# A change to a kernel

A Trainium2 kernel in Tile. Each change is traced through the code before it is run; then its result is given, and at the end why.

## The inputs

From the reference program:

~~~python
kernel_name = 'mk_conv_attn_hybrid_d2_conv_nhwc256_362c03'
~~~

The reference program's inputs, by name, type and shape:

~~~text
x: float32 [1, 64, 64, 256]
L0_conv_W1: float32 [256, 256, 1, 1]
L0_conv_W3: float32 [256, 256, 3, 3]
L0_conv_W5: float32 [256, 256, 5, 5]
L0_conv_Wdw: float32 [768, 1, 3, 3]
L0_conv_Wproj: float32 [256, 256, 1, 1]
L0_conv_temperature: float32 [8, 1, 1]
L1_attn_in_proj_w: float32 [2, 1024, 256]
L1_attn_conv_w: float32 [2, 512, 4]
L1_attn_conv_b: float32 [2, 512]
L1_attn_x_proj_w: float32 [2, 48, 512]
L1_attn_dt_proj_w: float32 [2, 512, 16]
L1_attn_dt_proj_b: float32 [2, 512]
L1_attn_A_log: float32 [2, 512, 16]
L1_attn_Dp: float32 [2, 512]
L1_attn_out_proj_w: float32 [2, 256, 512]
L1_attn_ln_g: float32 [256]
L1_attn_ln_b: float32 [256]
L1_attn_w1: float32 [512, 256]
L1_attn_b1: float32 [512]
L1_attn_w2: float32 [256, 512]
L1_attn_b2: float32 [256]
L1_ffn_Wr: float32 [256, 8]
L1_ffn_br: float32 [8]
L1_ffn_W1: float32 [8, 256, 512]
L1_ffn_b1: float32 [8, 512]
L1_ffn_W2: float32 [8, 512, 256]
L1_ffn_b2: float32 [8, 256]
L1_ffn_gamma: float32 [256]
L1_ffn_beta: float32 [256]
~~~

## The kernel

This version passes the check below. Parts that the changes do not touch are left out, as marked.

~~~python
from contextlib import ExitStack
import concourse.bass as bass
import concourse.tile as tile
from concourse import mybir
from concourse._compat import with_exitstack
from concourse.masks import make_identity
FP = mybir.dt.float32
BF = mybir.dt.bfloat16
I32 = mybir.dt.int32
U32 = mybir.dt.uint32
AF = mybir.ActivationFunctionType
ALU = mybir.AluOpType
AX = mybir.AxisListType
PSUM = bass.MemoryType.PSUM
DRAM = bass.MemoryType.DRAM
P = 128
H = W = 64
NT = H * W
C = 256
CT = C // P
N = 512
NCH = NT // N
NB = NT // P
ROWS = N // W
NE = 8
FF = 512
FT = FF // P
DI = 512
ET = DI // P
DS = 16
DR = 16
SQ = DS // 4
CAPACITY = 640.0
SAFE = 40.0
EXPERT_ROW = 2 * FF + 4 * C + FT + CT
ORDERED = {getattr(mybir.EngineType, e) for e in ("PE", "Activation", "DVE", "Pool", "SP")}
_FIELDS = [("wdw", 54), ("temp", 2)]
# ... lines 38 to 40 left out
COLS = {}
# ... lines 42 to 45 left out
NCOLS = _at
def step(gen, n=1):
    for _ in range(n):
        if gen is None or next(gen, StopIteration) is StopIteration:
            return False
    return True
def drain(gen):
    while step(gen):
        pass
class Ctx:
    def __init__(self, tc, pool, rows, small):
# ... lines 57 to 59 left out
        self.small = pool.tile([P, NCOLS], FP, name="small")
        nc.sync.dma_start(out=self.small, in_=small)
        self.ident = pool.tile([P, P], FP, name="ident")
        make_identity(nc, self.ident)
        self.mean_mat = pool.tile([P, P], FP, name="mean_mat")
        nc.vector.memset(self.mean_mat, 1.0 / C)
        self.eps = pool.tile([P, 1], FP, name="eps")
        nc.vector.memset(self.eps, 1e-5)
        self.minus_half = pool.tile([P, N // P], FP, name="minus_half")
        nc.vector.memset(self.minus_half, -0.5)
        self.sel = pool.tile([P, 32], FP, name="sel")
        nc.vector.tensor_reduce(self.sel, self.ident.rearrange("p (a b) -> p a b", b=4), AX.X, ALU.add)
    def col(self, name, i=0, n=1):
        a = COLS[name][0] + i
        return self.small[:, a : a + n]
def layer_norm(cx, pool, new_psum, src, dst, mul=None, rest=0):
    nc = cx.nc
    ps = new_psum()
    for t in range(CT):
        nc.tensor.matmul(ps, cx.mean_mat, src[:, t, :], start=t == 0, stop=t == CT - 1)
    yield "DVE"
    xc = pool.tile([P, CT, N], FP, name="ln_xc", tag="ln_xc", bufs=1)
    nc.vector.tensor_tensor(xc, src, ps[:, None, :].to_broadcast([P, CT, N]), ALU.subtract)
    yield "ACT"
    nc.scalar.activation(dst, xc, AF.Square)
    yield "PE"
    ps = new_psum()
    for t in range(CT):
        nc.tensor.matmul(ps, cx.mean_mat, dst[:, t, :], start=t == 0, stop=t == CT - 1)
    yield "ACT"
    rstd = pool.tile([P, N], FP, name="ln_rstd", tag="ln_rstd", bufs=1)
    nc.scalar.activation(rstd[0:1, :], ps[0:1, :], AF.Identity, bias=cx.eps[0:1, :])
    row = cx.rows.tile([1, N], FP, name="ln_row", tag="ln_row", bufs=2)
    nc.sync.dma_start(out=row, in_=rstd[0:1, :])
    few = pool.tile([P, N // P], FP, name="ln_few", tag="ln_few", bufs=1)
    nc.sync.dma_start(out=few, in_=row.rearrange("o (p j) -> (o p) j", p=P))
    for at in range(1 + rest):
        yield "POOL" if at == rest else "DMA"
    nc.gpsimd.tensor_tensor(few, few, cx.minus_half, ALU.pow)
    inv = cx.rows.tile([1, N], FP, name="ln_inv", tag="ln_inv", bufs=2)
    nc.sync.dma_start(out=inv.rearrange("o (p j) -> (o p) j", p=P), in_=few)
    nc.sync.dma_start(out=rstd, in_=inv.to_broadcast([P, N]))
    for at in range(1 + rest):
        yield "POOL" if at == rest else "DMA"
    (mul or nc.vector).tensor_tensor(dst, xc, rstd[:, None, :].to_broadcast([P, CT, N]), ALU.mult)
    yield "ACT"
def conv_phase(cx, xT, w1, w3, w5, temp, qd, kd, vd, uk, uv):
    nc, tc = cx.nc, cx.tc
    HR = 32
    LAG = 24
    TX = W // 4
    with ExitStack() as ctx:
        one = ctx.enter_context(tc.tile_pool(name="a_one", bufs=1))
        up = ctx.enter_context(tc.tile_pool(name="a_u", bufs=3))
        rp = ctx.enter_context(tc.tile_pool(name="a_r", bufs=1))
        tp = ctx.enter_context(tc.tile_pool(name="a_t", bufs=6))
        accp = ctx.enter_context(tc.tile_pool(name="a_acc", bufs=3))
        pcv = ctx.enter_context(tc.tile_pool(name="a_pcv", bufs=4, space=PSUM))
        pms = ctx.enter_context(tc.tile_pool(name="a_pms", bufs=1, space=PSUM))
        place = [one.tile([P, 36 * CT * TX], FP, name=f"v{i}") for i in range(9)]
# ... lines 120 to 124 left out
        xpad = one.tile([P, H + 4, CT, 4, TX + 1], FP, name="xpad")
# ... lines 126 to 129 left out
        pads = [one.tile([P, HR + 10, 6, TX], FP, name=f"pad{i}") for i in range(2)]
# ... lines 131 to 133 left out
        edges = {k: one.tile([P, 9, 6, TX], FP, name=f"edge{i}") for i, k in enumerate((0, 1, "q"))}
        out_t = one.tile([P, 4 * N], FP, name="out_t")
        wq = one.tile([P, CT, C], FP, name="wq")
        for t in range(CT):
            nc.sync.dma_start(out=wq[:, t, :], in_=w1[t, 0, :, 0, :])
        heads = one.tile([P, 32], FP, name="heads")
        pick = one.tile([P, P], FP, name="pick")
# ... lines 141 to 148 left out
        first_of = one.tile([P, 32], FP, name="first_of")
# ... lines 150 to 152 left out
        rep = one.tile([P, 4], FP, name="rep")
# ... lines 154 to 159 left out
        for t in range(CT):
            x = tp.tile([P, 4, 32], FP, name="px", tag="t")
# ... lines 162 to 164 left out
            y = one.tile([P, 4, 32], FP, name=f"px{t}")
            nc.vector.tensor_tensor(y, x, first_of[:, None, :].to_broadcast([P, 4, 32]), ALU.mult)
            ps = pms.tile([P, N], FP, name="ps", tag=f"ps{t}")
            nc.tensor.transpose(ps[:, 0:P], y.rearrange("p a b -> p (a b)"), cx.ident)
            pq = one.tile([P, P], FP, name=f"pick_q{t}")
            nc.vector.tensor_copy(pq, ps[:, 0:P])
            pick_q.append(pq)
        wdw = one.tile([P, 54], FP, name="wdw_s")
        for kind, f in ((0, 1.0), (1, -1.0 / 6.0), (2, -2.0 / 9.0)):
            nc.vector.tensor_scalar(wdw[:, 18 * kind : 18 * kind + 18], cx.col("wdw", 18 * kind, 18), f, None, ALU.mult)
        KS = {"k": 3, "v": 5}
        PTS = {"k": (1, 2, 3, 4, 0, 5), "v": (1, 2, 3, 4, 5, 6, 0, 7)}
        RAW = {"k": w3, "v": w5}
        UD = {"k": uk, "v": uv}
        def madd(out, x, f, y):
            nc.vector.scalar_tensor_tensor(out, x, f, y, ALU.mult, ALU.add)
        def plus(out, x, y, op=ALU.add):
            nc.vector.tensor_tensor(out, x, y, op)
        def load_raw(kind, co, dy, pool=rp, tag="wr"):
            n = KS[kind]
            r = pool.tile([P, 5, C], FP, name="wr", tag=tag)
            nc.gpsimd.dma_start(out=r[:, 0:n, :], in_=RAW[kind][co, :, :, dy, :].rearrange("x p c -> p x c"))
            return r
        def weights(kind, co, dy, r):
            s = tp.tile([P, 2, C], FP, name="wx", tag="t")
            x, y = s[:, 0, :], s[:, 1, :]
            w = [r[:, i, :] for i in range(KS[kind])]
            def pair(i):
                o = tp.tile([P, 2, C], FP, name="wo", tag="t")
                return o, lambda: [
                    nc.gpsimd.dma_start(out=UD[kind][co][i + v - 1][:, dy, :], in_=o[:, v, :]) for v in range(2)
                ]
# ... lines 197 to 229 left out
            def at_place(i):
                return place[i][:, 0 : n * CT * TX].rearrange("p (r j) -> p r j", j=TX)
            def stand(i, s):
                V[kind, half, i] = place[s].rearrange("p (r t j) -> p r t j", t=CT, j=TX)
                where[kind, half, i] = s
# ... lines 235 to 308 left out
        at = {"load": 0, "job": 0, "used": 0}
        def feed(depth=3):
            while at["job"] < len(jobs):
                while at["load"] < min(at["job"] + 3, len(jobs)):
                    (kind, half, t), i = jobs[at["load"]]
                    if kind != "q":
                        if (kind, t) not in ready:
                            break
                        u = us[at["load"]] = up.tile([P, 5, C], FP, name="u", tag="u")
# ... lines 318 to 327 left out
                ps = ms[n] = pcv.tile([P, N], FP, name="cv", tag="cv")
# ... lines 329 to 344 left out
        def product():
            feed()
            while at["used"] not in ms:
                assert step_fill()
                feed()
            n = at["used"]
            at["used"] += 1
            (kind, half, t), i = jobs[n]
            if kind != "q" and t == CT - 1:
                free.append(where.pop((kind, half, i)))
            return ms.pop(n)
        def rows4(x):
            return x.rearrange("p (r j) -> p r j", j=TX)
        def transform_out(kind, pad, r0):
            p, q, r, m = [rows4(out_t[:, N * i : N * i + N]) for i in range(4)]
            y = [pad[:, r0 : r0 + HR, 1 + i, :] for i in range(4)]
            def pair(a, b):
                one_, two = product(), product()
                c = tp.tile([P, N], FP, name="c", tag="t")
                nc.scalar.copy(c, two)
                plus(a, rows4(one_), rows4(c))
                plus(b, rows4(one_), rows4(c), ALU.subtract)
# ... lines 367 to 383 left out
        def sides(pad, r0):
            nc.scalar.copy(pad[:, r0 : r0 + HR, 0, 1:TX], pad[:, r0 : r0 + HR, 4, 0 : TX - 1])
            nc.scalar.copy(pad[:, r0 : r0 + HR, 5, 0 : TX - 1], pad[:, r0 : r0 + HR, 1, 1:TX])
        def depthwise(kind, half, t, pad):
            row0, n = (LAG, H - LAG) if half else (0, LAG)
            ch = {"q": 0, "k": CT, "v": 2 * CT}[kind] + t
            dst = accp.tile([P, (H - LAG) * W], FP, name="acc", tag="acc")
            def piece(b, tap):
                dy, dx = divmod(tap, 3)
                m = n // 2
                return (
                    dst[:, m * W * b : m * W * (b + 1)].rearrange("p (h w) -> p h w", w=W),
                    pad[:, m * b + dy : m * b + dy + m, dx : dx + 4, :].rearrange("p h s j -> p h (s j)"),
                    wdw[:, 9 * ch + tap : 9 * ch + tap + 1],
                )
# ... lines 399 to 413 left out
        def norm_sums():
            chunks = rows_left[:3]
            del rows_left[:3]
            busy[:] = chunks
            if not chunks:
                return
            ps = pms.tile([P, N], FP, name="ps", tag="ps0")
            for j, (a, _, _, _) in enumerate(chunks):
                sq = tp.tile([P, N], FP, name="sq", tag="t")
                nc.scalar.activation(sq, a, AF.Square)
                nc.tensor.matmul(ps[32 * j : 32 * j + 32, :], heads, sq, start=True, stop=True)
            later(lambda: norm_inverse(chunks, ps))
        def norm_inverse(chunks, ps):
            n = 32 * len(chunks)
            rn = rp.tile([P, N], FP, name="rn", tag="rn")
            nc.vector.tensor_scalar(rn[0:n, :], ps[0:n, :], 1e-24, None, ALU.max)
            nc.scalar.activation(rn[0:n, :], rn[0:n, :], AF.Sqrt)
            nc.vector.reciprocal(rn[0:n, :], rn[0:n, :])
            back = []
            for j, (_, kind, t, _) in enumerate(chunks):
                back.append(pms.tile([P, N], FP, name="ps", tag=f"ps{j}"))
                r = slice(32 * j, 32 * j + 32)
                nc.tensor.matmul(back[j], (pick_q[t] if kind == "q" else pick)[r, :], rn[r, :], start=True, stop=True)
            later(lambda: norm_apply(chunks, back))
        def norm_apply(chunks, back):
            for (a, kind, t, c), ps in zip(chunks, back):
                plus(a, a, ps, ALU.mult)
                if kind == "q":
                    s = tp.tile([P, N], FP, name="qo", tag="t")
                    nc.scalar.copy(
                        s.rearrange("p (h j r) -> p h r j", j=TX, r=4), a.rearrange("p (h r j) -> p h r j", r=4, j=TX)
                    )
                    a = s
                nc.gpsimd.dma_start(out=(qd if kind == "q" else kd)[t][:, N * c : N * c + N], in_=a)
            norm_sums()
        def turn(acc, t, at0, b0, n):
            for g in range(b0, b0 + n, 4):
                m = min(4, b0 + n - g)
                ps = pms.tile([P, 4, P], FP, name="tr", tag="tr")
                for i in range(m):
                    nc.tensor.transpose(ps[:, i, :], acc[:, P * (g + i) : P * (g + i + 1)], cx.ident)
                s = tp.tile([P, 4, P], FP, name="vs", tag="t")
                nc.scalar.copy(s[:, 0:m, :], ps[:, 0:m, :])
                nc.gpsimd.dma_start(out=vd[t][:, at0 + g : at0 + g + m, :], in_=s[:, 0:m, :])
        rows_left, busy, events, clock = [], [], [], [0]
        def later(f, lag=1):
            events.append((clock[0] + lag, f))
        def tick():
            clock[0] += 1
            due = [f for n, f in events if n <= clock[0]]
            events[:] = [(n, f) for n, f in events if n > clock[0]]
            for f in due:
                f()
        with tc.manual_schedule(engines=ORDERED):
            raw = [load_raw("k", 0, dy, accp, "acc") for dy in range(2)] + [load_raw("k", 0, 2)]
            mv = one.tile([P, CT, 2], FP, name="mv")
            stats = one.tile([P, CT, NCH, 6], FP, name="stats")
# ... lines 471 to 474 left out
            gmat = one.tile([P, P], FP, name="gmat")
            nc.sync.dma_start(out=gmat, in_=cx.gmat_in)
            gmean = one.tile([P, CT], FP, name="gmean")
            grstd = one.tile([P, CT], FP, name="grstd")
            gbias = one.tile([P, CT], FP, name="gbias")
            ps = pms.tile([P, N], FP, name="ps", tag="ps0")
# ... lines 481 to 483 left out
            dm = one.tile([P, CT], FP, name="dm")
# ... lines 485 to 487 left out
            ps = pms.tile([P, N], FP, name="ps", tag="ps1")
# ... lines 489 to 515 left out
            def all_weights(pieces):
                r = load_raw(*pieces[0])
                for n, p in enumerate(pieces):
                    yield from (True for _ in weights(*p, r))
                    if n + 1 < len(pieces):
                        r = load_raw(*pieces[n + 1])
                    if p[2] == KS[p[0]] - 1:
                        ready.add(p[0:2])
# ... lines 524 to 553 left out
                    def evacuate():
                        for i in range(4):
                            r = r0 + 16 * (i // 2)
                            nc.scalar.copy(
                                pad[:, r : r + 16, 1 + 2 * (i % 2) : 3 + 2 * (i % 2), :],
                                product().rearrange("p (h s j) -> p h s j", s=2, j=TX),
                            )
                        sides(pad, r0)
                        yield
# ... lines 563 to 583 left out
    def __init__(self, t, oT):
        self.t, self.oT = t, oT
def attention_phase(cx, xT, wproj, qd, kd, vd, x1d, ud):
    nc, tc = cx.nc, cx.tc
    with ExitStack() as ctx:
        one = ctx.enter_context(tc.tile_pool(name="b_one", bufs=1))
        qp = ctx.enter_context(tc.tile_pool(name="b_q", bufs=2))
        ep = ctx.enter_context(tc.tile_pool(name="b_e", bufs=10))
        sp = ctx.enter_context(tc.tile_pool(name="b_s", bufs=6))
        sm = ctx.enter_context(tc.tile_pool(name="b_sm", bufs=2))
        op = ctx.enter_context(tc.tile_pool(name="b_o", bufs=2))
        tl = ctx.enter_context(tc.tile_pool(name="b_tl", bufs=1))
        psc = ctx.enter_context(tc.tile_pool(name="b_psc", bufs=3, space=PSUM))
        pav = ctx.enter_context(tc.tile_pool(name="b_pav", bufs=1, space=PSUM))
        wpj = one.tile([P, CT, C], FP, name="wpj")
        nc.sync.dma_start(out=wpj, in_=wproj)
        ones = one.tile([P, 32], FP, name="ones")
        nc.vector.memset(ones, 1.0)
        kS = one.tile([P, CT, NT], FP, name="kS")
        vT = one.tile([P, NB, C], FP, name="vT")
        def load_kv(t):
            for b in range(0, NB, 8):
                nc.sync.dma_start(out=kS[:, t, P * b : P * b + 8 * P], in_=kd[t][:, P * b : P * b + 8 * P])
                nc.sync.dma_start(out=vT[:, b : b + 8, P * t : P * t + P], in_=vd[t][:, b : b + 8, :])
        def pair():
            return psc.tile([P, 2, N], FP, name="sc", tag="sc")
        def load_q(c):
            q_t = qp.tile([P, CT, N], FP, name="q", tag="q")
            for t in range(CT):
                nc.sync.dma_start(out=q_t[:, t, :], in_=qd[t][:, N * c : N * c + N])
            return q_t
        def project(c, oT):
            xr = tl.tile([P, CT, N], FP, name="xr", tag="xr")
# ... lines 617 to 626 left out
            x1 = tl.tile([P, CT, N], FP, name="x1", tag="x1")
# ... lines 628 to 630 left out
            u = tl.tile([P, CT, N], FP, name="u", tag="u")
# ... lines 632 to 634 left out
        def add(xs, ys):
            out = []
            for x, y in zip(xs, ys):
                out.append(sp.tile([P, 2, N], FP, name="s", tag="s"))
                nc.vector.tensor_tensor(out[-1], x, y, ALU.add)
            return out
        def weigh(g, kb, es):
            t = g.t
            for h in range(4):
                nc.tensor.matmul(
                    g.av[32 * h : 32 * h + 32, :], vT[:, kb, P * t + 32 * h : P * t + 32 * h + 32],
                    es[h // 2][:, h % 2, :], start=kb == 0, stop=kb == NB - 1,
                )
            if kb == NB - 1:
                g.o = sm.tile([P, N], FP, name="o", tag="o")
                nc.scalar.copy(g.o, g.av)
        def sum_up(g, kb, ss):
            if kb == 3:
                g.den = pav.tile([P, N], FP, name="den", tag="den")
            for h in range(4):
                nc.tensor.matmul(
                    g.den[32 * h : 32 * h + 32, :], ones, ss[h // 2][:, h % 2, :],
                    start=kb == 3, stop=kb == NB - 1,
                )
            if kb == NB - 1:
                rs = sm.tile([P, N], FP, name="rs", tag="rs")
                nc.vector.reciprocal(rs, g.den)
                nc.vector.tensor_tensor(g.oT[:, g.t, :], g.o, rs, ALU.mult)
# ... lines 663 to 666 left out
        for c in range(NCH):
# ... lines 668 to 670 left out
            oT = op.tile([P, CT, N], FP, name="oT", tag="oT")
            for t in range(CT):
                g, four = Group(t, oT), []
                for kb in range(NB):
# ... lines 675 to 682 left out
                    for i in range(2):
                        e = ep.tile([P, 2, N], FP, name="e", tag="e")
# ... lines 685 to 688 left out
                    if kb == 0:
                        g.av = pav.tile([P, N], FP, name="av", tag="av")
# ... lines 691 to 709 left out
def general_attention_phase(cx, xT, wproj, over, qs, qd, kd, vd, md, x1d, ud):
    nc, tc = cx.nc, cx.tc
    with tc.tile_pool(name="g_q", bufs=2) as pool:
        for t in range(CT):
            q_t = pool.tile([P, NT], FP, name="q", tag="q")
# ... lines 715 to 717 left out
    with ExitStack() as ctx:
        one = ctx.enter_context(tc.tile_pool(name="g_one", bufs=1))
        kbp = ctx.enter_context(tc.tile_pool(name="g_kb", bufs=1))
        ep = ctx.enter_context(tc.tile_pool(name="g_e", bufs=4))
        sm = ctx.enter_context(tc.tile_pool(name="g_sm", bufs=2))
        tl = ctx.enter_context(tc.tile_pool(name="g_tl", bufs=1))
        psc = ctx.enter_context(tc.tile_pool(name="g_psc", bufs=2, space=PSUM))
        pav = ctx.enter_context(tc.tile_pool(name="g_pav", bufs=2, space=PSUM))
        pmx = ctx.enter_context(tc.tile_pool(name="g_pmx", bufs=1, space=PSUM))
        wpj = one.tile([P, CT, C], FP, name="wpj")
        nc.sync.dma_start(out=wpj, in_=wproj)
        oT = one.tile([P, CT, NT], FP, name="oT")
        vT = one.tile([P, NB, C], FP, name="vT")
        for t in range(CT):
            nc.sync.dma_start(out=vT[:, :, P * t : P * t + P], in_=vd[t])
        kz = [one.tile([P, NT], FP, name=f"kz{i}") for i in range(2)]
        va = [one.tile([P, NB, 2, 64], FP, name=f"va{i}") for i in range(2)]
        qx = [one.tile([P, 2, N], FP, name=f"qx{i}") for i in range(3)]
        qb = [one.tile([P, 2, N], BF, name=f"qb{i}") for i in range(3)]
# ... lines 737 to 744 left out
        def rows(p, h):
            r = 64 * (p % 2) + 32 * h
            return slice(r, r + 32)
        def load_pair(p):
            i = p % 2
            for h in range(2):
                nc.sync.dma_start(out=kz[i][64 * h : 64 * h + 32, :], in_=kd[p // 2][rows(p, h), :])
            nc.gpsimd.tensor_copy(
                va[i][:, :, :, 0:32], vT[:, :, 64 * p : 64 * p + 64].rearrange("p b (h c) -> p b h c", h=2)
            )
        def maxima(p):
            load_pair(p)
            kb16 = kbp.tile([P, NT], BF, name="kb16", tag="kb16")
            nc.gpsimd.tensor_copy(kb16, kz[p % 2])
            nmx = sm.tile([P, 2, NB], FP, name="nmx", tag="nmx")
            def load_q(c):
                for h in range(2):
                    nc.gpsimd.dma_start(
                        out=qb[c % 3][64 * h : 64 * h + 32, h, :], in_=qd[p // 2][rows(p, h), N * c : N * c + N]
                    )
            load_q(0)
            for b in range(NB):
                if b % 4 == 0 and b // 4 + 1 < NCH:
                    load_q(b // 4 + 1)
                part = sm.tile([P, 2, NCH], FP, name="part", tag="part")
                for kc in range(NCH):
                    ps = pmx.tile([P, 2, N], FP, name="mx", tag="mx")
# ... lines 772 to 780 left out
            ps = pmx.tile([P, 2, N], FP, name="mx", tag="mx")
            nc.tensor.transpose(ps[0:64, 0, 0:P], nmx.rearrange("p h b -> p (h b)"), cx.ident)
            nmT = sm.tile([64, P], FP, name="nmT", tag="nmT")
# ... lines 784 to 786 left out
        def project(c):
            xr = tl.tile([P, CT, N], FP, name="xr", tag="xr")
            nc.sync.dma_start(out=xr, in_=xT[:, N * c : N * c + N].rearrange("(t p) n -> p t n", p=P))
            yield
            ps = pmx.tile([P, 2, N], FP, name="mx", tag="mx")
# ... lines 792 to 798 left out
            x1 = tl.tile([P, CT, N], FP, name="x1", tag="x1")
# ... lines 800 to 802 left out
            u = tl.tile([P, CT, N], FP, name="u", tag="u")
            yield from layer_norm(cx, tl, lambda: pmx.tile([P, 2, N], FP, name="mx", tag="mx")[:, 0, :], x1, u)
            nc.sync.dma_start(out=ud[c], in_=u)
            yield
        def load_qx(p, c):
            q_t = qx[c % 3]
            for h in range(2):
                nc.sync.dma_start(
                    out=q_t[64 * h : 64 * h + 32, h, :], in_=qd[p // 2][rows(p, h), N * c : N * c + N]
                )
                nc.sync.dma_start(
                    out=q_t[64 * h + 32 : 64 * h + 33, h, :],
                    in_=md[p].rearrange("(h r) c -> h (r c)", h=2)[h : h + 1, N * c : N * c + N],
                )
        drain(maxima(0))
        behind = None
        for p in range(4):
# ... lines 820 to 823 left out
            for c in range(NCH):
# ... lines 825 to 827 left out
                av = pav.tile([P, N], FP, name="av", tag="av")
                def weigh(kb, e):
                    for h in range(2):
                        nc.tensor.matmul(
                            av[64 * h : 64 * h + 64, :], va_p[:, kb, h, :], e[:, h, :],
                            start=kb == 0, stop=kb == NB - 1,
                        )
                last = None
                for kb in range(NB):
                    ps = psc.tile([P, 2, N], FP, name="sc", tag="sc")
# ... lines 838 to 841 left out
                    e = ep.tile([P, 2, N], FP, name="e", tag="e")
# ... lines 843 to 848 left out
                rs = sm.tile([P, N], FP, name="rs", tag="rs")
# ... lines 850 to 859 left out
def mamba_phase(cx, w_in, w_x, w_dt, w_out, w1, w2, x1d, ud, bcd, dtd, x2d, u2d, usum):
    nc, tc = cx.nc, cx.tc
    with ExitStack() as ctx:
        one = ctx.enter_context(tc.tile_pool(name="c_one", bufs=1))
        pr = ctx.enter_context(tc.tile_pool(name="c_pr", bufs=2))
        sp = ctx.enter_context(tc.tile_pool(name="c_sp", bufs=1))
        bcp = ctx.enter_context(tc.tile_pool(name="c_bc", bufs=5))
        dtp = ctx.enter_context(tc.tile_pool(name="c_dt", bufs=3))
        up = ctx.enter_context(tc.tile_pool(name="c_u", bufs=3))
        hp = ctx.enter_context(tc.tile_pool(name="c_h", bufs=4))
        ip = ctx.enter_context(tc.tile_pool(name="c_i", bufs=2))
        tl = ctx.enter_context(tc.tile_pool(name="c_tl", bufs=1))
        pda = ctx.enter_context(tc.tile_pool(name="c_pda", bufs=2, space=PSUM))
        py = ctx.enter_context(tc.tile_pool(name="c_py", bufs=1, space=PSUM))
        pmm = ctx.enter_context(tc.tile_pool(name="c_pmm", bufs=2, space=PSUM))
        ptl = ctx.enter_context(tc.tile_pool(name="c_ptl", bufs=1, space=PSUM))
        win, wx, wout, aneg, halo, state, taps = [], [], [], [], [], [], []
        halos = one.tile([P, 2, ET, 3], FP, name="halos")
        nc.vector.memset(halos, 0.0)
        odd = one.tile([P, 2], FP, name="odd")
# ... lines 880 to 882 left out
        for d in range(2):
# ... lines 884 to 886 left out
            ):
                t_ = one.tile(shape, FP, name=f"{nm}{d}")
                nc.sync.dma_start(out=t_, in_=src[d])
                lst.append(t_)
            a = one.tile([P, ET * DS], FP, name=f"aneg{d}")
            nc.scalar.activation(a, cx.col(f"alog{d}", 0, ET * DS), AF.Exp)
            nc.vector.tensor_scalar(a, a, -1.0, -1e-30, ALU.mult, ALU.min)
            aneg.append(a)
            halo.append(halos[:, d])
            st = one.tile([P, DI // 32, SQ], FP, name=f"state{d}")
            nc.vector.memset(st, 0.0)
            state.append(st)
            tp = one.tile([P, ET * 4, P], FP, name=f"taps{d}")
            for j in range(ET * 4):
                nc.vector.tensor_scalar(tp[:, j, :], cx.ident, cx.col(f"convw{d}", j), None, ALU.mult)
            taps.append(tp)
        wdt = one.tile([32 + DR, DI], FP, name="wdt")
        for d in range(2):
            nc.sync.dma_start(out=wdt[32 * d : 32 * d + DR, :], in_=w_dt[d])
        w1s = one.tile([P, CT, 2 * C], FP, name="w1s")
        nc.sync.dma_start(out=w1s, in_=w1)
        w2s = one.tile([P, FT, C], FP, name="w2s")
        nc.sync.dma_start(out=w2s, in_=w2)
        skip = [one.tile([P, ET, P], FP, name=f"skip{d}") for d in range(2)]
        for d in range(2):
            for e in range(ET):
                nc.vector.tensor_scalar(
                    skip[d][:, e, :].rearrange("q (j p) -> q j p", j=4), cx.ident.rearrange("q (p j) -> q j p", j=4),
                    cx.col(f"dp{d}", e), None, ALU.mult,
                )
        b1c = one.tile([P, FT], FP, name="b1c")
        nc.vector.tensor_scalar(b1c, cx.col("b1", 0, FT), 0.01, None, ALU.mult)
        def mm_psum():
            return pmm.tile([P, N], FP, name="mm", tag="mm")
        def tl_psum():
            return ptl.tile([P, N], FP, name="tl", tag="tl")
        def in_proj(d, u, e):
            ps = mm_psum()
            for t in range(CT):
                nc.tensor.matmul(
                    ps, win[d][:, t, P * e : P * e + P], u[:, t, ::-1] if d else u[:, t, :],
                    start=t == 0, stop=t == CT - 1,
                )
            return ps
        def load_u(i):
            c, d = divmod(i, 2)
            u = sp.tile([P, CT, N], FP, name="u", tag="u")
            nc.sync.dma_start(out=u, in_=ud[NCH - 1 - c if d else c])
            gots[i] = {"u": u}
        def in_pair(q, e):
            return [in_proj(q % 2, gots[q]["u"], e), in_proj(q % 2, gots[q]["u"], e + 1)]
        def few():
            return sp.tile([P, N], FP, name="few", tag="few", bufs=3)
        def prepare(q):
            d, got = q % 2, gots[q]
            ps = in_pair(q, 0)
            yield
            xp = sp.tile([P, ET, N + 3], FP, name="xp", tag="wide")
# ... lines 945 to 949 left out
            for v in range(2):
                nc.scalar.copy(xp[:, 2 + v, 3:], ps[v])
            nc.scalar.copy(halo[d], xp[:, :, N : N + 3])
            for _ in range(4):
                yield
            xc = None
            for e in range(ET + 1):
                if e > 0:
                    xc = got["xc"] = xc or pr.tile([P, ET, N], FP, name="xc", tag="xc")
                    nc.scalar.activation(xc[:, e - 1, :], ps, AF.Identity, bias=cx.col(f"convb{d}", e - 1))
                if e < ET:
                    ps = mm_psum()
# ... lines 962 to 965 left out
                yield
            nc.scalar.activation(xc, xc, AF.Silu)
            yield
            ps = mm_psum()
# ... lines 970 to 980 left out
            for e in range(ET + 1):
                if e > 0:
                    ex = sp.tile([P, ET, N + 3], FP, name="ex", tag="wide")[:, :, 0:N] if e == 1 else ex
                    dt = dt or sp.tile([P, ET, N], FP, name="dt", tag="dt")
# ... lines 985 to 1008 left out
            for at, (v, e) in enumerate(((0, 0), (1, 0), (0, 1), (1, 1), (0, 2), (0, 3))):
# ... lines 1010 to 1014 left out
                if at in (1, 3):
                    z = sp.tile([P, 2, N], FP, name="z", tag="z", bufs=3)
                    got.setdefault("z", []).append(z)
                    for f in range(2):
                        nc.scalar.copy(z[:, f, :], zs[f])
                if at == 3 and q + 1 < 2 * NCH:
                    load_u(q + 1)
                yield
        def dt_piece(q, v, e, ex=None):
            dt, xc = gots[q]["dt"], gots[q]["xc"]
            if v == 0:
                nc.gpsimd.tensor_tensor(dt[:, e, :], dt[:, e, :], ex[:, e, :], ALU.add)
                if e == 0:
                    firsts[q] = ip.tile([P, ET], FP, name="first", tag="first", bufs=1)
                nc.gpsimd.tensor_tensor(firsts[q][:, e : e + 1], dt[:, e, 0:1], odd[:, 0:1], ALU.add)
                if e % 2:
                    first_rows[q, e // 2] = cx.rows.tile([P, 2], FP, name="first_row", tag="first_row", bufs=2)
                    nc.sync.dma_start(out=first_rows[q, e // 2], in_=firsts[q][:, e - 1 : e + 1])
            else:
                x = few()
                nc.gpsimd.tensor_tensor(x, dt[:, e, :], xc[:, e, :], ALU.mult)
                nc.gpsimd.tensor_tensor(dt[:, e, 0:1], dt[:, e, 0:1], odd[:, 1:2], ALU.add)
                for w, piece in enumerate((dt[:, e, :], x)):
                    nc.sync.dma_start(out=dtd[2 * q + w][e].rearrange("p j n -> (p j) n"), in_=piece)
        def load_first(q, h):
            t_ = got_first[q, h] = ip.tile([P, 4, 2], FP, name="first_r", tag="first_r", bufs=1)
            rows = first_rows.pop((q, h)).rearrange("(c j) e -> c (j e)", j=4)
            nc.sync.dma_start(out=t_.rearrange("p j e -> p (j e)"), in_=rows[:, None].to_broadcast([32, 4, 8]))
        def carry(q, h, part):
            tiles = slice(2 * h, 2 * h + 2)
            if part == 0:
                x = brought[q, h] = ip.tile([P, 2, 2, SQ], FP, name="brought", tag="in")
                first = got_first.pop((q, h)).rearrange("p (a b) e -> p e a b", b=2)[:, :, :, 1]
                a = aneg[q % 2].rearrange("p (e a b k) -> p e a b k", e=ET, a=2, b=2)[:, tiles, :, 1, :]
                nc.gpsimd.tensor_tensor(x, a, first[..., None].to_broadcast([P, 2, 2, SQ]), ALU.mult)
            elif part == 1:
                nc.scalar.activation(brought[q, h], brought[q, h], AF.Exp)
            else:
                old = state[q % 2].rearrange("p (e a b) k -> p e a b k", a=2, b=2)[:, tiles, :, 1, :]
                nc.gpsimd.tensor_tensor(brought[q, h], brought[q, h], old, ALU.mult)
        def load_bc(i, k):
            tiles = []
            for nm, r in (("b", 0), ("c", DS)):
                t_ = bcp.tile([P, N], FP, name=nm, tag=nm)
                rows = bcd[i][r : r + DS, :].rearrange("(s k) n -> k s n", s=4)[k]
                nc.sync.dma_start(out=t_, in_=rows[None].to_broadcast([32, 4, N]))
                tiles.append(t_)
            bcs[i, k] = tiles
        def load_dt(i, e, j):
            tiles = []
            for v, nm in enumerate(("dtr", "dtxr")):
                t_ = dtp.tile([P, 2, N], FP, name=nm, tag=nm)
                rows = dtd[2 * i + v][e, :, j : j + 2, :].rearrange("p j n -> p (j n)")
                nc.sync.dma_start(
                    out=t_.rearrange("p j n -> p (j n)"), in_=rows[:, None].to_broadcast([32, 4, 2 * N])
                )
                tiles.append(t_)
            dts[i, e, j] = tiles
        def output(i):
            c, d = divmod(i, 2)
            g = gots[i]["xc"]
            if d == 0:
                m_of[c] = tl.tile([P, CT, N], FP, name="m", tag="m", bufs=2)
            for co in range(CT):
# ... lines 1079 to 1086 left out
                else:
                    nc.vector.tensor_tensor(m_of[c][:, co, :], m_of[c][:, co, :], ps, ALU.add)
            yield
        def tail(c):
            m = m_of[c]
            hn = tl.tile([P, CT, N], FP, name="hn", tag="hn")
            yield from layer_norm(cx, tl, tl_psum, m, hn, nc.gpsimd, 2)
            x1 = tl.tile([P, CT, N], FP, name="x1", tag="ln_xc")
            nc.sync.dma_start(out=x1, in_=x1d[c])
            for t in range(CT):
                nc.scalar.activation(
                    hn[:, t, :], hn[:, t, :], AF.Identity, scale=cx.col("lng", t), bias=cx.col("lnb", t)
                )
            yield "DMA"
            yield "POOL"
            nc.gpsimd.tensor_tensor(m, x1, m, ALU.add)
            yield "PE"
            a1 = [
                tl.tile([P, 2, N], FP, name="a1a", tag="ln_xc"), tl.tile([P, 2, N], FP, name="a1b", tag="a1b"),
            ]
            for f in range(FT):
                ps = tl_psum()
                for t in range(CT):
                    nc.tensor.matmul(ps, w1s[:, t, P * f : P * f + P], hn[:, t, :], start=t == 0, stop=t == CT - 1)
                yield "ACT"
                a = a1[f // 2][:, f % 2, :]
                nc.scalar.activation(a, ps, AF.Identity, scale=0.01, bias=b1c[:, f : f + 1])
                yield "PE"
                nc.vector.scalar_tensor_tensor(a, ps, cx.col("b1", f), a, ALU.add, ALU.max)
            x2 = m
            for co in range(CT):
                ps = tl_psum()
                for f in range(FT):
                    nc.tensor.matmul(
                        ps, w2s[:, f, P * co : P * co + P], a1[f // 2][:, f % 2, :], start=f == 0, stop=f == FT - 1
                    )
                yield "DMA"
                yield "PE"
                nc.vector.scalar_tensor_tensor(
                    x2[:, co, :], ps, cx.col("b2", co), m[:, co, :], ALU.add, ALU.add
                )
            nc.sync.dma_start(out=x2d[c], in_=x2)
            u2 = tl.tile([P, CT, N], FP, name="u2", tag="hn")
            yield from layer_norm(cx, tl, tl_psum, x2, u2, nc.gpsimd, 2)
            nc.sync.dma_start(out=u2d[c], in_=u2)
            nc.vector.tensor_reduce(usum[:, :, c : c + 1], u2, AX.X, ALU.add)
            yield "DMA"
        slots = [
            (i, e, k, j) for i in range(2 * NCH) for e in range(ET) for k in range(SQ) for j in (0, 2)
        ]
        SPS = ET * SQ * 2
        firsts, first_rows, got_first, brought = {}, {}, {}, {}
        gots, bcs, dts, m_of, das, us, ys, hs = {}, {}, {}, {}, {}, {}, {}, {}
        def decay(n):
            if n >= len(slots):
                return
            i, e, k, j = slots[n]
            da = das[n] = pda.tile([P, 2, N], FP, name="da", tag="da")
            for v in range(2):
                a = SQ * (4 * e + j + v) + k
                nc.scalar.activation(
                    da[:, v, :], dts[i, e, j][0][:, v, :], AF.Exp, scale=aneg[i % 2][:, a : a + 1]
                )
        def inflow(n):
            if n >= len(slots):
                return
            i, e, k, j = slots[n]
            u = us[n] = up.tile([P, 2, N], FP, name="dbx", tag="dbx")
            nc.gpsimd.tensor_tensor(
                u, dts[i, e, j][1], bcs[i, k][0][:, None, :].to_broadcast([P, 2, N]), ALU.mult
            )
        def recur(n):
            i, e, k, j = slots[n]
            da, u = das[n].rearrange("p v n -> p (v n)"), us.pop(n).rearrange("p v n -> p (v n)")
            nc.vector.tensor_tensor_scan(
                da, da, u, state[i % 2][:, 4 * e + j, k : k + 1], ALU.mult, ALU.add
            )
            da = das[n]
            h = hs[n] = hp.tile([P, 2, N], FP, name="h", tag="h")
            nc.vector.tensor_tensor(h, da, bcs[i, k][1][:, None, :].to_broadcast([P, 2, N]), ALU.mult)
        def bring(n):
            if n >= len(slots) or n in there:
                return
            there.add(n)
            i, e, k, j = slots[n]
            nc.scalar.activation(
                us[n][:, 1, 0:1], us[n][:, 1, 0:1], AF.Identity, bias=brought[i, e // 2][:, e % 2, j // 2, k : k + 1]
            )
        def keep(n):
            i, e, k, j = slots[n]
            g = 4 * e + j
            nc.scalar.copy(state[i % 2][:, g : g + 2, k], das.pop(n)[:, :, N - 1])
        def sum_states(n):
            i, e, k, _ = slots[n]
            if k == 0:
                ys[i, e] = py.tile([P, N], FP, name="y", tag="y")
                nc.tensor.matmul(ys[i, e], skip[i % 2][:, e, :], gots[i]["xc"][:, e, :], start=True, stop=False)
            for j in range(4):
                nc.tensor.matmul(
                    ys[i, e][32 * j : 32 * j + 32, :], cx.sel, hs[n + j // 2][:, j % 2, :],
                    start=False, stop=k == SQ - 1,
                )
            del hs[n], hs[n + 1]
        def close(i, e):
            g, z = gots[i]["xc"], gots[i]["z"]
            nc.vector.tensor_tensor(g[:, e, :], ys.pop((i, e)), z[e // 2][:, e % 2, :], ALU.mult)
        there = set()
        CARRY = {30: (0, 0), 31: (0, 2), 9: (1, 0), 11: (1, 2)}
        AHEAD = 3
        FULL = {
            "PE": {0, 1, 2, 3, 4, 5, 6, 7, 9, 18, 19, 20, 21, 24, 26, 29, 30},
            "ACT": {0, 6, 7, 8, 16, 17, 18, 19, 20, 21, 22, 23, 30, 31},
            "POOL": {0, 1, 2, 4, 24, 25, 26, 27, 28, 29, 30, 31},
            "DVE": {8, 16},
            "DMA": {},
        }
        needs = ["PE"]
        with tc.manual_schedule(engines=ORDERED):
            load_u(0)
# ... lines 1206 to 1208 left out
            for k in range(SQ):
# ... lines 1210 to 1219 left out
            step(coming, AHEAD)
            tails, prep, out = [], None, None
            for n, (i, e, k, j) in enumerate(slots):
                at = n % SPS
                if at == 0:
                    prep, coming = coming, None
                if at in CARRY and i + (at > 16) < 2 * NCH:
                    carry(i + (at > 16), *CARRY[at])
                inflow(n + 2)
# ... lines 1229 to 1236 left out
                if nxt[0] < 2 * NCH:
                    if e == ET - 1 and j == 0:
                        load_bc(i + 1, k)
                    if (k, j) == (1, 2):
                        load_dt(*nxt, 0)
                    if (k, j) == (2, 2):
                        load_dt(*nxt, 2)
                if j == 0 and n > 0:
                    sum_states(n - 2)
                    if k == 0:
                        close(*slots[n - 2][:2])
                        if e == 0:
                            out = output(i - 1)
                if 1 <= at <= 3 and out is not None:
                    step(out)
                    if at == 3:
                        out = None
                        if (i - 1) % 2:
                            tails.append(tail((i - 1) // 2))
                if at == 0:
                    for z in gots[i]["z"]:
                        nc.scalar.activation(z, z, AF.Silu)
                step(prep)
                if at >= SPS - AHEAD and i + 2 < 2 * NCH:
                    coming = coming or prepare(i + 2)
                    step(coming)
                if i > 0 and at in (2, 4):
                    dt_piece(i, 1, 2 if at == 2 else 3)
                if at == 1:
                    load_first(i, 1)
                elif at in (10, 30) and i + (at > 16) < 2 * NCH:
                    carry(i + (at > 16), at < 16, 1)
                if tails and (i == 2 * NCH - 1 or at not in FULL[needs[0]]):
                    needs[0] = next(tails[0], None)
                    if needs[0] is None:
                        tails.pop(0)
                        needs[0] = "PE"
            sum_states(len(slots) - 2)
            close(2 * NCH - 1, ET - 1)
            drain(output(2 * NCH - 1))
            for t in tails:
                drain(t)
            drain(tail(NCH - 1))
def expert_phase(cx, experts, x2d, u2d, usum, outT):
    nc, tc = cx.nc, cx.tc
    with ExitStack() as ctx:
        one = ctx.enter_context(tc.tile_pool(name="d_one", bufs=1))
        io = ctx.enter_context(tc.tile_pool(name="d_io", bufs=3))
        hp = ctx.enter_context(tc.tile_pool(name="d_h", bufs=2))
        tl = ctx.enter_context(tc.tile_pool(name="d_tl", bufs=2))
        pmm = ctx.enter_context(tc.tile_pool(name="d_pmm", bufs=4, space=PSUM))
        po = ctx.enter_context(tc.tile_pool(name="d_po", bufs=2, space=PSUM))
        pln = ctx.enter_context(tc.tile_pool(name="d_pln", bufs=2, space=PSUM))
        mean = one.tile([P, CT], FP, name="mean")
        nc.vector.tensor_reduce(mean, usum, AX.X, ALU.add)
        mrep = one.tile([P, CT, P], FP, name="mrep")
        nc.vector.tensor_scalar(mrep, mean[:, :, None].to_broadcast([P, CT, P]), 1.0 / NT, None, ALU.mult)
        ps = pln.tile([P, N], FP, name="ln", tag="ln")
# ... lines 1295 to 1298 left out
        logits = one.tile([P, NE], FP, name="logits")
        nc.vector.tensor_tensor(logits, ps[:, 0:NE], cx.col("br", 0, NE), ALU.add)
        def softmax(x, nm):
            nmax = one.tile([P, 1], FP, name=f"nmax{nm}")
            nc.vector.tensor_reduce(nmax, x, AX.X, ALU.max, negate=True)
            ex = one.tile([P, NE], FP, name=f"ex{nm}")
            nc.scalar.activation(ex, x, AF.Exp, bias=nmax)
            tot = one.tile([P, 1], FP, name=f"tot{nm}")
            nc.vector.tensor_reduce(tot, ex, AX.X, ALU.add)
            nc.vector.reciprocal(tot, tot)
            nc.vector.tensor_scalar(ex, ex, tot, None, ALU.mult)
            return ex
        rw = softmax(logits, 0)
        load = one.tile([P, NE], FP, name="load")
        nc.vector.tensor_scalar(load, rw, float(NT), None, ALU.mult)
        over = one.tile([P, NE], U32, name="over")
        nc.vector.tensor_scalar(over, load, CAPACITY, None, ALU.is_gt)
        cut = one.tile([P, NE], FP, name="cut")
# ... lines 1317 to 1322 left out
        top = one.tile([P, NE], FP, name="top")
        which = one.tile([P, NE], U32, name="which")
        nc.vector.max_with_indices(top, which, rw)
        tw = one.tile([P, 2], FP, name="tw")
        den = one.tile([P, 1], FP, name="den")
# ... lines 1328 to 1333 left out
        lane = one.tile([P, 1], I32, name="lane")
        nc.gpsimd.iota(lane, [[0, 1]], base=0, channel_multiplier=1)
        lanef = one.tile([P, 1], FP, name="lanef")
        nc.vector.tensor_copy(lanef, lane)
        rowf = one.tile([P, 2], FP, name="rowf")
        nc.vector.tensor_copy(rowf, which[:, 0:2])
        nc.vector.tensor_scalar(rowf, rowf, float(P), lanef, ALU.mult, ALU.add)
        w1s, w2s, b1s = [], [], []
        b2s = one.tile([P, CT], FP, name="b2s")
        for k in range(2):
            row = one.tile([P, 1], U32, name=f"row{k}")
            nc.vector.tensor_copy(row, rowf[:, k : k + 1])
            ew = one.tile([P, EXPERT_ROW], FP, name=f"ew{k}")
# ... lines 1347 to 1350 left out
            w2k = one.tile([P, FT, C], FP, name=f"w2k{k}")
# ... lines 1352 to 1361 left out
        def load(c):
            u = io.tile([P, CT, N], FP, name="u", tag="u")
            nc.sync.dma_start(out=u, in_=u2d[c])
            x = io.tile([P, CT, N], FP, name="x", tag="x")
            nc.sync.dma_start(out=x, in_=x2d[c])
            return u, x
        def finish(c, r, x):
            o = io.tile([P, CT, N], FP, name="o", tag="o")
            yield from layer_norm(cx, tl, lambda: pln.tile([P, N], FP, name="ln", tag="ln"), r, o)
            for t in range(CT):
                nc.vector.tensor_scalar(
                    o[:, t, :], o[:, t, :], cx.col("gamma", t), cx.col("beta", t), ALU.mult, ALU.add
                )
            nc.vector.tensor_tensor(o, o, x, ALU.add)
            nc.sync.dma_start(out=outT[:, N * c : N * c + N].rearrange("(t p) n -> p t n", p=P), in_=o)
            yield
        behind = None
        for c in range(NCH):
            u, x = load(c)
            h = hp.tile([P, 2, FT, N], FP, name="h", tag="h")
            for k in range(2):
                for f in range(FT):
                    ps = pmm.tile([P, N], FP, name="mm", tag="mm")
# ... lines 1385 to 1390 left out
            r = tl.tile([P, CT, N], FP, name="r", tag="r")
            for co in range(CT):
                ps = po.tile([P, N], FP, name="o", tag="o")
# ... lines 1394 to 1409 left out
):
    const = ctx.enter_context(tc.tile_pool(name="const", bufs=1))
    dram = ctx.enter_context(tc.tile_pool(name="dram", bufs=1, space=DRAM))
    nc = tc.nc
    cx = Ctx(tc, const, dram, small)
    cx.gmat_in = gmat
    usum = const.tile([P, CT, NCH], FP, name="usum")
    def scratch(n, shape, nm):
        return [dram.tile(shape, FP, name=f"{nm}{i}") for i in range(n)]
# ... lines 1419 to 1435 left out
    temp = const.tile([P, CT], FP, name="temp")
    nc.vector.tensor_scalar(temp, cx.col("temp", 0, CT), SAFE, -SAFE, ALU.min, ALU.max)
    over = const.tile([P, CT], FP, name="over")
# ... lines 1439 to 1441 left out
    hot = const.tile([P, NE], FP, name="hot")
    nc.vector.tensor_scalar(hot, cx.col("heads", 0, NE), -1.0, None, ALU.mult)
    nc.vector.tensor_tensor(hot, hot, cx.col("heads", 0, NE), ALU.max)
    hottest = const.tile([P, 1], FP, name="hottest")
    nc.vector.tensor_reduce(hottest, hot, AX.X, ALU.max)
    beyond = const.tile([P, 1], I32, name="beyond")
# ... lines 1448 to 1458 left out
    def chan(a):
        a = a.reshape(-1, P, *a.shape[1:])
        return np.moveaxis(a, 0, 1).reshape(P, -1)
    def quads(a):
        return a.reshape(DI // 32, 32, SQ, 4).transpose(1, 3, 0, 2).reshape(P, -1)
    def weave(a):
        return np.moveaxis(a.reshape(ET, 4, 32, *a.shape[1:]), 1, 2).reshape(a.shape)
    def lhs(w):
        return np.moveaxis(w.T.reshape(-1, P, w.shape[0]), 0, 1)
    def conv_w(w):
        k = w.shape[-1]
        return w.reshape(CT, P, CT, P, k, k).transpose(0, 5, 3, 4, 2, 1).reshape(CT, k, P, k, C)
# ... lines 1471 to 1512 left out
def kernel(**inputs):
# ... lines 1514 to 1518 left out
    for name, value in _layout(inputs).items():
        value = np.ascontiguousarray(value)
        arrays[f"in_{name}"] = value
        args[name] = nc.dram_tensor(f"in_{name}", value.shape, mybir.dt.from_np(value.dtype), kind="ExternalInput").ap()
    args["outT"] = nc.dram_tensor("outT", (C, NT), FP, kind="ExternalOutput").ap()
# ... lines 1524 to 1528 left out
~~~

## The check

Each version is built for the chip and then run in the instruction-level simulator with its race detector on. The run must end, and the outputs must be finite and agree with the reference within bounds. A version can fail by a data race, a semaphore race, a deadlock, NaN or inf, wrong values, a read of memory that it has not written, or a refusal by the build. The simulator fills memory that was never written with NaN and refuses most reads of bytes that still belong to an earlier tile. Tile gives a tile its slot at its first write; tiles of one tag take their slots in the order in which the code first writes them, while other ready work may be reordered; a deadlock over slots is found when the kernel is built.

## Change 1, to the kernel above

~~~diff
--- before.py
+++ after.py
@@ -947,10 +947,11 @@
                 nc.scalar.copy(xp[:, v, 3:], ps[v])
             ps = in_pair(q, 2)
             yield
+            yield
             for v in range(2):
                 nc.scalar.copy(xp[:, 2 + v, 3:], ps[v])
             nc.scalar.copy(halo[d], xp[:, :, N : N + 3])
-            for _ in range(4):
+            for _ in range(3):
                 yield
             xc = None
             for e in range(ET + 1):
@@ -1036,6 +1037,9 @@
                 nc.gpsimd.tensor_tensor(dt[:, e, 0:1], dt[:, e, 0:1], odd[:, 1:2], ALU.add)
                 for w, piece in enumerate((dt[:, e, :], x)):
                     nc.sync.dma_start(out=dtd[2 * q + w][e].rearrange("p j n -> (p j) n"), in_=piece)
+        def silu_z(q):
+            for z in gots[q]["z"]:
+                nc.scalar.activation(z, z, AF.Silu)
         def load_first(q, h):
             t_ = got_first[q, h] = ip.tile([P, 4, 2], FP, name="first_r", tag="first_r", bufs=1)
             rows = first_rows.pop((q, h)).rearrange("(c j) e -> c (j e)", j=4)
@@ -1118,18 +1122,20 @@
                 ps = tl_psum()
                 for f in range(FT):
                     nc.tensor.matmul(
-                        ps, w2s[:, f, P * co : P * co + P], a1[f // 2][:, f % 2, :], start=f == 0, stop=f == FT - 1
+                        ps, w2s[:, f, P * co : P * co + P], a1[f // 2][:, f % 2, :], start=f == 0, stop=False
                     )
-                yield "DMA"
+                nc.tensor.matmul(ps, cx.ident, m[:, co, :], start=False, stop=True)
+                yield "ACT"
+                nc.scalar.activation(x2[:, co, :], ps, AF.Identity, bias=cx.col("b2", co))
                 yield "PE"
-                nc.vector.scalar_tensor_tensor(
-                    x2[:, co, :], ps, cx.col("b2", co), m[:, co, :], ALU.add, ALU.add
-                )
             nc.sync.dma_start(out=x2d[c], in_=x2)
             u2 = tl.tile([P, CT, N], FP, name="u2", tag="hn")
             yield from layer_norm(cx, tl, tl_psum, x2, u2, nc.gpsimd, 2)
             nc.sync.dma_start(out=u2d[c], in_=u2)
-            nc.vector.tensor_reduce(usum[:, :, c : c + 1], u2, AX.X, ALU.add)
+            yield "ACT"
+            for t in range(CT):
+                sink = tl.tile([P, N], FP, name="sink", tag="ln_xc")
+                nc.scalar.activation(sink, u2[:, t, :], AF.Identity, accum_out=usum[:, t, c : c + 1])
             yield "DMA"
         slots = [
             (i, e, k, j) for i in range(2 * NCH) for e in range(ET) for k in range(SQ) for j in (0, 2)
@@ -1195,9 +1201,9 @@
         AHEAD = 3
         FULL = {
             "PE": {0, 1, 2, 3, 4, 5, 6, 7, 9, 18, 19, 20, 21, 24, 26, 29, 30},
-            "ACT": {0, 6, 7, 8, 16, 17, 18, 19, 20, 21, 22, 23, 30, 31},
-            "POOL": {0, 1, 2, 4, 24, 25, 26, 27, 28, 29, 30, 31},
-            "DVE": {8, 16},
+            "ACT": {0, 1, 7, 8, 9, 16, 17, 18, 19, 20, 22, 23, 24, 25, 30, 31},
+            "POOL": {2, 4, 24, 25, 26, 27, 28, 29, 30, 31},
+            "DVE": {},
             "DMA": {},
         }
         needs = ["PE"]
@@ -1206,6 +1212,7 @@
             drain(prepare(0))
             for e in range(2, ET):
                 dt_piece(0, 1, e)
+            silu_z(0)
             for k in range(SQ):
                 load_bc(0, k)
             load_dt(0, 0, 0)
@@ -1253,9 +1260,8 @@
                         out = None
                         if (i - 1) % 2:
                             tails.append(tail((i - 1) // 2))
-                if at == 0:
-                    for z in gots[i]["z"]:
-                        nc.scalar.activation(z, z, AF.Silu)
+                if at == SPS - 1 and i + 1 < 2 * NCH:
+                    silu_z(i + 1)
                 step(prep)
                 if at >= SPS - AHEAD and i + 2 < 2 * NCH:
                     coming = coming or prepare(i + 2)
@@ -1266,8 +1272,11 @@
                     load_first(i, 1)
                 elif at in (10, 30) and i + (at > 16) < 2 * NCH:
                     carry(i + (at > 16), at < 16, 1)
-                if tails and (i == 2 * NCH - 1 or at not in FULL[needs[0]]):
-                    needs[0] = next(tails[0], None)
+                done = None
+                while tails and (i == 2 * NCH - 1 or at not in FULL[needs[0]]):
+                    if done and (done, needs[0]) != ("ACT", "PE"):
+                        break
+                    done, needs[0] = needs[0], next(tails[0], None)
                     if needs[0] is None:
                         tails.pop(0)
                         needs[0] = "PE"
~~~

### Trace

**Step 1. The hunks in order.**
- `prepare`: one `yield` is added before the copies of the second `in_pair`, and `range(4)` becomes `range(3)`. It touches the two `pmm` slots (tag `mm`), `xp` (tag `wide`) and `halo[d]`.
- `silu_z(q)`: a new helper that applies Silu in place to the two `z` tiles of `gots[q]`.
- `tail`, x2: `stop=False` on the four w2 matmuls. A fifth matmul with `cx.ident` and `m[:, co, :]` closes the group. An ACT Identity with bias `b2` writes `x2`, which is `m`, in place of the DVE op.
- `tail`, usum: the DVE reduce becomes two ACT Identity passes into `sink` (tag `ln_xc`), with `accum_out=usum[:, t, c : c + 1]`.
- `FULL`: the ACT, POOL and DVE sets change.
- Main loop: `silu_z(0)` goes before the loop, and `silu_z(i + 1)` runs at `at == 31` in place of Silu at `at == 0`.
- The tail driver becomes a `while` that may take a second chunk.

**Step 2. The extra yield: does anything else take an `mm` slot while both are held?** `prepare(i+2)` takes its first steps at `at` 29, 30 and 31. Step 2 (30) copies the first pair out and issues `in_pair(q, 2)`. Step 3 (31) now does nothing. Step 4, at `at` 0 of the next trip, copies `ps[v]`. Before, the copies came at 31, so the new window runs from 31 to 0.

Possible users of `mm` there are `output` and the older `prepare`. `out` is stepped only under `1 <= at <= 3`, after the copies at 0. The older `prepare(i+1)` calls `load_u(q + 1)` in its chunk 3. The `u` tag has one buffer, so its `in_proj` calls precede that, and printed chunks 4 and 5 make no z copies. Lines 1010 to 1014 of `prepare` are left out, so their content is not guessed. Total yields are unchanged (1+3 against 0+4), so every later step of `prepare` falls where it fell before.

**Step 3. `halo` and `xp` one step later.** `nc.scalar.copy(halo[d], xp[:, :, N : N + 3])` still follows the two copies that fill `xp[:, 2]` and `xp[:, 3]`. The next user of `halo[d]` is `prepare(q+2)`, two trips later. The convolution loop starts after the same total count.

**Step 4. Are both `z` tiles written when `silu_z(i + 1)` runs at 31?** It stands before `step(prep)` at 31, so `prepare(i+1)` has had 3 + 31 = 34 steps. The second `z` is appended in final-loop chunk 3. Chunk 5, at least two yields later, must have run within the 35 steps available, since `prep, coming = coming, None` drops the generator after step 35 and `dt_piece(..., 0, 3)` belongs to it. So chunk 3 falls at step 33 or earlier, and 33 < 34.

Trip i=0 handles z of 1, a middle trip i=7 handles 8, and i=14 handles 15. At i=15 the guard `i + 1 < 2 * NCH` stops it. `silu_z(0)` follows `drain(prepare(0))`. Each z gets Silu exactly once. The first reader is `close(i, 0)` at `at` 8 of trip i, after it.

**Step 5. Does anything overwrite `gots[i+1]`?** `load_u(q + 1)` inside `prepare(i+1)` assigns `gots[i+2]`, so the `z` list under key i+1 stays.

**Step 6. The x2 group.** The PSUM tile is `[P, 512]` fp32, one bank. f=0 has `start=True`; f=1 to 3 and the ident matmul have `start=False`, so they add. The ident matmul gives `ident.T @ m[:, co, :]`, which is `m`. The sum is w2·a1 + m, and the ACT bias adds `b2`: the old result.

`x2 = m`: could the ACT write spoil m before it is read? For co=0 the matmul reads `m[:, 0, :]`, then ACT writes the same slice after reading `ps`. For co=1 the slice `m[:, 1, :]` is still old. Tile tracks this write-after-read. ACT may read PSUM and write SBUF, and `bias` is a [P,1] column. `ptl` has one slot: co=1's first matmul waits for co=0's ACT read, which precedes it in program order.

**Step 7. `sink` on `ln_xc` with one buffer.** The tiles of the tag within a tail are xc, x1, a1a, xc, sink, sink. Sink t=0 needs the second xc released. Its last reader is the gpsimd multiply into `u2`, traced before `yield "ACT"`. Sink t=1 needs sink t=0 released, and that has only its ACT writer. The next tail's xc comes later, because only `tails[0]` is advanced. The shape `[P, N]` fits the largest tile of the tag. No release is traced after the acquisition that needs it.

**Step 8. `accum_out`.** The target is fp32 [P,1] in SBUF. The Trainium skill's activation-table page says the accumulator output sums fp32 results along the free dim, and Identity makes that the sum of u2. Does the write overwrite `usum` or add to unwritten bytes? No memset of `usum` is printed, and lines 1419 to 1435 are left out. The skill describes an engine accumulator, not a read of the destination, but does not state the reset. This remains a small doubt. Columns 0 to 7 for both t are each written once, before `expert_phase` reduces `usum`.

**Step 9. The driver.** With `done=None` the first chunk runs if the slot is allowed; a second runs only for ("ACT","PE"). After that `done` is "PE", and the next need is ACT or DVE, so it breaks. At the end of a tail `done` is "DMA", which breaks as well. An emptied `tails` ends the while.

**Step 10. Does a tail finish before its `m` slot is wanted?** Tail c starts at i=2c+2, `at` 3. `m` has two buffers, and m of c+2 is first written by `output(2c+4)` at i=2c+5. Running the sets by hand:
- PE 8, DVE 9, ACT and PE 10, ACT 11, DMA 12 and 13, POOL 14, DMA 15 and 16, POOL 17, ACT 21, DMA 22, POOL 23.
- PE 25, ACT 26, PE 27, ACT and PE 28, ACT 29, PE 31.
- Next trip: ACT 2, PE 8, ACT and PE 10, ACT and PE 11, DVE 12, ACT and PE 13, ACT 14, DMA 15 and 16, POOL 17, DMA 18 and 19, POOL 20, ACT 21, sink at 26, DMA 27.

It ends before trip 2c+4, so tails do not pile up and `m` is free in time. The last tail is drained after the loop.

**Step 11. Weighing.** No new access lacks a tracked producer. The riskiest are `silu_z(i + 1)` at 31, closed by the step count against the drop at `prep, coming = coming, None`, and the unseeded `accum_out`, which rests on overwrite behaviour. The forecast is a pass, with NaN through `usum` as the distant alternative.

Verdict before the run: it passes the check (chance of passing: 86 in 100).

### Result

The version passed the check. It also gave the right result on a Trainium2 chip.

## Why change 1 passed

A near version deadlocked:

~~~text
DeadlockException: Deadlock detected!
Tile m_16739 (needed by I-16763, InstTensorCopy from kernel.py::1088) is waiting for a slot of tag 'm' (without tag= or offset=, a tile's tag is its name) of pool 'c_tl' (bufs=2); all of that tag's slots are held by m_14108, m_15431.
Tile dbx_16821 (needed by I-16822, InstTensorTensor from kernel.py::1157) is waiting for a slot of tag 'dbx' (without tag= or offset=, a tile's tag is its name) of pool 'c_u' (bufs=3); all of that tag's slots are held by dbx_16747, dbx_16775, dbx_16795.
[cut]
~~~

From that version to this one:

~~~diff
--- before.py
+++ after.py
@@ -915,4 +915,6 @@
                     cx.col(f"dp{d}", e), None, ALU.mult,
                 )
+        b1c = one.tile([P, FT], FP, name="b1c")
+        nc.vector.tensor_scalar(b1c, cx.col("b1", 0, FT), 0.01, None, ALU.mult)
         def mm_psum():
             return pmm.tile([P, N], FP, name="mm", tag="mm")
@@ -1112,6 +1114,8 @@
                     nc.tensor.matmul(ps, w1s[:, t, P * f : P * f + P], hn[:, t, :], start=t == 0, stop=t == CT - 1)
                 yield "ACT"
-                nc.scalar.activation(a1[f // 2][:, f % 2, :], ps, AF.Prelu, bias=cx.col("b1", f), alpha=0.01)
+                a = a1[f // 2][:, f % 2, :]
+                nc.scalar.activation(a, ps, AF.Identity, scale=0.01, bias=b1c[:, f : f + 1])
                 yield "PE"
+                nc.vector.scalar_tensor_tensor(a, ps, cx.col("b1", f), a, ALU.add, ALU.max)
             x2 = m
             for co in range(CT):
@@ -1198,7 +1202,7 @@
         FULL = {
             "PE": {0, 1, 2, 3, 4, 5, 6, 7, 9, 18, 19, 20, 21, 24, 26, 29, 30},
-            "ACT": {0, 1, 6, 7, 8, 9, 16, 17, 18, 19, 20, 21, 22, 23, 24, 25, 30, 31},
-            "POOL": {0, 1, 2, 4, 24, 25, 26, 27, 28, 29, 30, 31},
-            "DVE": {8, 16},
+            "ACT": {0, 1, 7, 8, 9, 16, 17, 18, 19, 20, 22, 23, 24, 25, 30, 31},
+            "POOL": {2, 4, 24, 25, 26, 27, 28, 29, 30, 31},
+            "DVE": {},
             "DMA": {},
         }
@@ -1269,6 +1273,9 @@
                 elif at in (10, 30) and i + (at > 16) < 2 * NCH:
                     carry(i + (at > 16), at < 16, 1)
-                if tails and (i == 2 * NCH - 1 or at not in FULL[needs[0]]):
-                    needs[0] = next(tails[0], None)
+                done = None
+                while tails and (i == 2 * NCH - 1 or at not in FULL[needs[0]]):
+                    if done and (done, needs[0]) != ("ACT", "PE"):
+                        break
+                    done, needs[0] = needs[0], next(tails[0], None)
                     if needs[0] is None:
                         tails.pop(0)
~~~

The riskiest place is the pacing of `tail`. `m_of` tiles have `bufs=2`, so tail c must finish reading its `m` before `output(2c+4)` writes a new one, at trip 2c+5, `at` 1 to 3. Under `manual_schedule` each engine keeps its traced order, so a late tail chunk can stand, directly or through work on other engines, behind the instruction that needs its slot.

With the new sets and the `while`, a hand run puts tail c's last read of `m` (the second `layer_norm`'s subtract) at trip 2c+3, `at` 12, and its end at `at` 27. No backlog forms.

The near version ran one chunk per slot, under fuller ACT, POOL and DVE sets. By hand (not run), tail 0 ends at trip 4, `at` 28, after tail 1 was queued. Tail 1 starts at trip 4, `at` 31, and its subtract falls at trip 7, `at` 9, while the `m` of tail 3, the second after tail 1's, is wanted at trip 7, `at` 1 to 3. The message agrees: `m_16739` waits while `m_14108, m_15431` hold both slots, and the `dbx` wait is likely a consequence. Which `m` blocked is likely, not named.

The deciding rule comes from the code and the message: a slot must be released by work that does not stand behind the instruction that needs it. The near version ended in the build; the changed version passed the simulator and, separately, the chip.

The trace in hindsight. Step 10 decided it: its slots, recounted, hold (first tail chunk at 8, second `layer_norm` subtract at 12 of the next trip, end at 27), and it names trip 2c+5 as the deadline. The near version's deadlock is exactly the failure it tests for. Step 8's doubt on `accum_out` is settled for this kernel by the right values in the simulator and on the chip. Steps 2, 4 and 8 touch left-out lines, step 4 by assuming that the last `dt_piece` belongs to `prepare`; the result settles these too.

To carry over. When a change alters how many chunks a generator may run per slot of a hand-ordered schedule, run whole generators one after another through the slot sets, with any backlog carried over, and compare each one's last read or write of each pooled tile with the slot that first writes the later tile that needs its buffer.
